# A change to a kernel

A Trainium2 kernel in Tile for eight cores. Each change is traced through the code before it is run; then its result is given, and at the end why.

## The kernel

This version passes the check below.

~~~python
from contextlib import ExitStack
import concourse.bass as bass
import concourse.tile as tile
from concourse import mybir
BF = mybir.dt.bfloat16
F32 = mybir.dt.float32
ACT = mybir.ActivationFunctionType
ALU = mybir.AluOpType
AX = mybir.AxisListType
B, S, H, D = 4, 93, 16, 64
T = B * S
NO = 11
NB = 8 + NO
POOL_COPIES = (0, 1, 2, 5, 8)
SCATTER_AT = {9: (0,), 10: (1,), 11: (2,), 12: (3,), 13: (4,), 14: (5,), 15: (6,), 17: (7,), 19: (8,)}
COPY_AT = {6: (3,), 7: (4,), 9: (6, 5), 11: (8,), 12: (7,), 13: (9,), 15: (10,)}
NS = NB * 64
F16 = mybir.dt.float16
I32 = mybir.dt.int32
TT = 124
EPS = 1e-5
GROUPS = [list(range(8))]
def input_shard_spec():
    return {"x": (("core_a", "core_b", "hbm"), None, None)}
LIMIT = 40.0
def sync_dep(tc, inst, on, kind=mybir.DependencyClass.Sync):
    tc.add_manual_dep(inst.ins, on.ins.name, mybir.DependencyInfo(kind, mybir.DependencyReason.DATA), reason="order")
def kernel(tc, ins, outs):
    nc = tc.nc
    out = outs[0]
    with (
        tc.sbuf_pool(name="w", bufs=1) as wp,
        tc.sbuf_pool(name="s", bufs=1) as sp,
    ):
        es = ExitStack()
        ep = es.enter_context(tc.sbuf_pool(name="e", bufs=1))
        x = ins["x"]
        xs = ep.tile([94, B, 320], BF, name="xs")
        nc.vector.memset(xs[64:94, :, 240:320], 0.0)
        nc.sync.dma_start(out=xs[0:93, :, :], in_=x[:, 0:372, :].rearrange("b (j f) d -> j b (f d)", f=4))
        CH = [(0, 107), (107, 107), (214, 106)]
        w1 = ep.tile([107, 3, 2, 256], BF, name="w1")
        W1 = ins["L0_tok_W1"].rearrange("(h r) n -> r h n", h=2)
        vec = ep.tile([4, 256], BF, name="vec")
        w2 = ep.tile([128, 2, 256], BF, name="w2")
        for c, (o, n) in enumerate(CH):
            (nc.sync if c == 1 else nc.scalar).dma_start(out=w1[0:n, c, :, :], in_=W1[o:o + n])
        nc.scalar.dma_start(out=xs[93:94, :, 0:240], in_=x[:, 372:375, :].rearrange("b f d -> b (f d)").unsqueeze(0))
        nc.sync.dma_start(out=w2[:], in_=ins["L0_tok_W2"].rearrange("(k p) n -> p k n", p=128))
        nc.scalar.preload_act_table_set("natural_log_exp_and_others")
        wqk = ep.tile([128, 2, 2, 1024], BF, name="wqk")
        wqkv = ep.tile([128, 3, 16, 2, 64], BF, name="wqkv")
        wo = wp.tile([128, 8, 256], BF, name="wo")
        rw = wp.tile([128, 2, 8], BF, name="rw")
        up0 = wp.tile([128, 2, 1024], BF, name="up0")
        dn0 = wp.tile([128, 8, 256], BF, name="dn0")
        wr = wp.tile([128, 8, 4096], BF, name="wr")
        for i in range(3):
            nc.sync.dma_start(out=wqkv[:, i].rearrange("p h k d -> p h (k d)"),
                              in_=ins["L0_attn_kernel"][i].rearrange("h (p k) d -> p h (k d)", k=2))
        def late_loads(after):
            wov = ins["L0_attn_WO"][0].rearrange("(d p two) m -> two d p m", two=2, p=8)
            ds = [nc.sync.dma_start(out=wo[t * 64:(t + 1) * 64, :, :], in_=wov[t]) for t in range(2)]
            ds.append(nc.sync.dma_start(out=rw[:], in_=ins["L0_ffn_router_w"].rearrange("(k p) e -> p k e", p=128)))
            for e in range(9):
                us = ins["L0_ffn_shared_up"][0] if e == 0 else ins["L0_ffn_routed_up"][e - 1]
                dd = ins["L0_ffn_shared_down"][0] if e == 0 else ins["L0_ffn_routed_down"][e - 1]
                ds.append(nc.sync.dma_start(out=up0[:] if e == 0 else wr[:, e - 1, 0:2048].rearrange("p (k f) -> p k f", k=2),
                                            in_=us.rearrange("(k p) f -> p k f", p=128)))
                ds.append(nc.sync.dma_start(out=dn0[:] if e == 0 else wr[:, e - 1, 2048:4096].rearrange("p (k m) -> p k m", k=8),
                                            in_=dd.rearrange("(k p) m -> p k m", p=128)))
            for d in ds:
                sync_dep(tc, d, after)
        identf = wp.tile([128, 128], F32, name="identf")
        nc.gpsimd.memset(identf[:], 0.0)
        nc.gpsimd.affine_select(out=identf[:], in_=identf[:], compare_op=ALU.not_equal, fill=1.0, base=0,
                                pattern=[[-1, 128]], channel_multiplier=1)
        for i, nm in enumerate(["L0_tok_b1", "L0_tok_b2", "L0_tok_gamma", "L0_tok_beta"]):
            nc.gpsimd.dma_start(out=vec[i:i + 1, :], in_=ins[nm].rearrange("(a p) -> a p", a=1))
        ident = wp.tile([128, 128], BF, name="ident")
        nc.vector.tensor_copy(ident[:], identf[:])
        ones = wp.tile([128, 128], BF, name="ones")
        nc.vector.memset(ones[:], 1.0)
        onesm = wp.tile([128, 128], BF, name="onesm")
        nc.vector.memset(onesm[:], 1.0 / 256)
        onesf = wp.tile([128, 1], F32, name="onesf")
        nc.vector.memset(onesf[:], 1.0)
        onesff = wp.tile([128, 128], F32, name="onesff")
        nc.vector.memset(onesff[:], 1.0)
        mhalf = wp.tile([128, 2], F32, name="mhalf")
        nc.vector.memset(mhalf[:], -0.5)
        epsc = wp.tile([128, 1], F32, name="epsc")
        nc.vector.memset(epsc[:], EPS)
        seli = wp.tile([32, 4], I32, name="seli")
        nc.gpsimd.iota(seli[:], [[-1, 4]], base=4, channel_multiplier=1)
        sel = wp.tile([32, 4], F32, name="sel")
        nc.vector.tensor_scalar(out=seli[:], in0=seli[:], scalar1=3, scalar2=None, op0=ALU.bitwise_and)
        nc.vector.tensor_scalar(out=sel[:], in0=seli[:], scalar1=0.0, scalar2=0.125, op0=ALU.is_equal, op1=ALU.mult)
        iotaS = wp.tile([128, NS], F16, name="iotaS")
        io8 = wp.tile([128, 8], F32, name="io8")
        io64 = wp.tile([128, 5], F32, name="io64")
        iob = wp.tile([1, NO], F32, name="iob")
        tri = wp.tile([128, 128], BF, name="tri")
        v = ep.tile([93, B, 16, 65], BF, name="v")
        def more_constants():
            nc.gpsimd.memset(v[:, :, :, 64:65], 1.0)
            nc.gpsimd.iota(iotaS[:], [[1, NS]], base=0, channel_multiplier=0, allow_small_or_imprecise_dtypes=True)
            nc.gpsimd.iota(io8[:], [[1, 8]], base=0, channel_multiplier=0, allow_small_or_imprecise_dtypes=True)
            nc.gpsimd.iota(io64[:], [[64, 5]], base=64, channel_multiplier=0, allow_small_or_imprecise_dtypes=True)
            nc.gpsimd.iota(iob[:], [[1, NO]], base=7, channel_multiplier=0, allow_small_or_imprecise_dtypes=True)
            nc.gpsimd.memset(tri[:], 1.0)
            nc.gpsimd.affine_select(out=tri[:], in_=tri[:], compare_op=ALU.is_gt, fill=0.0, base=0,
                                    pattern=[[1, 128]], channel_multiplier=-1)
        more_constants()
        wsq = ep.tile([128, 2], F32, name="wsq")
        junk = ep.tile([128, 2048], BF, name="junk")
        xT = ep.tile([107, 3, B, 94], BF, name="xT")
        hT = ep.tile([128, 2, T], F32, name="hT")
        hhi = sp.tile([128, 2, T], BF, name="hhi")
        hlo = sp.tile([128, 2, T], BF, name="hlo")
        xn = sp.tile([128, 2, T], BF, name="xn")
        with tc.psum_pool(name="p1", bufs=1) as pp:
            pwm = pp.tile([128, 128], F32, name="pwm")
            def warm(n, after=None):
                for _ in range(n):
                    mm = nc.tensor.matmul(pwm[:], ones[:], ones[:], start=True, stop=True)
                    if after is not None:
                        sync_dep(tc, mm, after)
            warm(42)
            for c, (o, n) in enumerate(CH):
                pt = pp.tile([107, B, 94], BF, name="pt", bufs=2)
                for b in range(B):
                    nc.tensor.transpose(pt[0:n, b, :], xs[:, b, o:o + n], ident[0:94, 0:94])
                (nc.vector.tensor_copy if c != 1 else nc.scalar.copy)(xT[0:n, c, :, :], pt[0:n, :, :])
            pv = pp.tile([128, 4, 4], BF, name="pv", tag="sm")
            for m in range(2):
                nc.tensor.transpose(pv[:, m, :], vec[:, m * 128:(m + 1) * 128], ident[0:4, 0:4])
                nc.tensor.transpose(pv[:, 2 + m, :], vec[:, m:256:2], ident[0:4, 0:4])
            vecT = sp.tile([128, 4, 4], F32, name="vecT")
            nc.vector.tensor_copy(vecT[:], pv[:])
            h1f = ep.tile([128, 2, T], F32, name="h1f")
            h1h = ep.tile([128, 2, T], BF, name="h1h")
            h1l = ep.tile([128, 2, T], BF, name="h1l")
            for m in range(2):
                ph = pp.tile([128, T], F32, name="ph", bufs=2)
                i = 0
                for c, (o, n) in enumerate(CH):
                    for hf in range(2):
                        nc.tensor.matmul(ph[:].rearrange("p (b s) -> p b s", b=B),
                                         w1[0:n, c, hf, m * 128:(m + 1) * 128],
                                         xT[0:n, c, :, hf:hf + 93], start=i == 0, stop=i == 5)
                        i += 1
                nc.scalar.activation(h1f[:, m, :], ph[:], ACT.Relu, bias=vecT[:, m, 0:1])
                nc.vector.tensor_copy(h1h[:, m, :], h1f[:, m, :])
                nc.vector.tensor_tensor(h1l[:, m, :], h1f[:, m, :], h1h[:, m, :], ALU.subtract)
            h2 = ep.tile([128, 2, T], F32, name="h2")
            st6 = ep.tile([128, 2, 6], F32, name="st6")
            mv = ep.tile([128, 2, 2], F32, name="mv")
            msm = ep.tile([128, 2], F32, name="msm")
            phs = [pp.tile([128, T], F32, name="ph", bufs=2) for m in range(2)]
            for m in range(2):
                ph = phs[m]
                i = 0
                for src in (h1h, h1l):
                    for k in range(2):
                        mm = nc.tensor.matmul(ph[:], w2[:, k, m:256:2], src[:, k, :], start=i == 0, stop=i == 3)
                        i += 1
                rl = nc.scalar.activation(h2[:, m, :], ph[:], ACT.Relu, bias=vecT[:, 2 + m, 1:2])
                nc.vector.bn_stats(st6[:, m, :], h2[:, m, :])
                nc.vector.bn_aggr(mv[:, m, :], st6[:, m, :])
            nc.vector.tensor_tensor(msm[:], mv[:, :, 0], mv[:, :, 0], ALU.mult)
            nc.vector.tensor_tensor(mv[:, :, 1], mv[:, :, 1], msm[:], ALU.add)
            ps4 = pp.tile([4, 128], F32, name="ps4", tag="sm")
            nc.tensor.transpose(ps4[:], mv[:].rearrange("p a b -> p (a b)"), identf[:])
            mine = ep.tile([4, 128], F32, name="mine")
            mi = nc.vector.tensor_copy(mine[:], ps4[:])
            every = ep.tile([32, 128], F32, name="every")
            with tc.collective(replica_groups=GROUPS, shared_outs=[every[:]], sems=1) as cc:
                (recv,) = cc.sems
                inc = cc.remote_dma_broadcast_einops(every[:], mine[:], remote_sem=recv, repeat="R p f -> S (R p) f")
                cc.wait_inc(recv, inc, acquire=[every[:]])
            for i in range(2):
                for k in range(2):
                    cpy = nc.vector.tensor_copy(wqk[:, i, k, :].rearrange("p (h d) -> p h d", d=64), wqkv[:, i, :, k, :])
                    sync_dep(tc, cpy, mi, mybir.DependencyClass.NoSync)
            for i in range(2):
                sq = nc.scalar.activation(junk[:], wqkv[:, i].rearrange("p h k d -> p (h k d)"), ACT.Square, accum_out=wsq[:, i:i + 1])
                sync_dep(tc, sq, rl, mybir.DependencyClass.NoSync)
            warm(14, after=mi)
            pg = pp.tile([128, 2, 2], F32, name="pg", tag="sm")
            nc.tensor.matmul(pg[:].rearrange("p a b -> p (a b)"), every[:], sel[:], start=True, stop=True)
            g = ep.tile([128, 2, 2], F32, name="g")
            gi = nc.vector.tensor_copy(g[:], pg[:])
            late_loads(gi)
            warm(38, after=gi)
            var = ep.tile([128, 2], F32, name="var")
            ab = ep.tile([128, 2, 2], F32, name="ab")
            nc.vector.tensor_tensor(var[:], g[:, :, 0], g[:, :, 0], ALU.mult)
            nc.vector.tensor_tensor(var[:], g[:, :, 1], var[:], ALU.subtract)
            nc.scalar.activation(var[:], var[:], ACT.Ln, bias=epsc[:])
            nc.scalar.activation(var[:], var[:], ACT.Exp, scale=-0.5)
            nc.vector.tensor_tensor(ab[:, 0, :], var[:], vecT[:, 2:4, 2], ALU.mult)
            nc.vector.tensor_tensor(ab[:, 1, :], g[:, :, 0], ab[:, 0, :], ALU.mult)
            nc.vector.tensor_tensor(ab[:, 1, :], vecT[:, 2:4, 3], ab[:, 1, :], ALU.subtract)
            hsq = ep.tile([128, 2, T], BF, name="hsq")
            for m in range(2):
                nc.vector.tensor_scalar(out=hhi[:, m, :], in0=h2[:, m, :], scalar1=ab[:, 0, m:m + 1], scalar2=ab[:, 1, m:m + 1],
                                        op0=ALU.mult, op1=ALU.add)
            nc.scalar.activation(hsq[:, 0, :], h2[:, 0, :], ACT.Square, scale=ab[:, 0, 0:1], bias=ab[:, 1, 0:1])
            nc.vector.tensor_tensor(hsq[:, 1, :], hhi[:, 1, :], hhi[:, 1, :], ALU.mult)
            for m in range(2):
                if m == 0:
                    nc.scalar.activation(hT[:, m, :], h2[:, m, :], ACT.Identity, scale=ab[:, 0, m:m + 1], bias=ab[:, 1, m:m + 1])
                else:
                    nc.vector.tensor_scalar(out=hT[:, m, :], in0=h2[:, m, :], scalar1=ab[:, 0, m:m + 1], scalar2=ab[:, 1, m:m + 1],
                                            op0=ALU.mult, op1=ALU.add)
                nc.gpsimd.tensor_tensor(hlo[:, m, :], hT[:, m, :], hhi[:, m, :], ALU.subtract)
            pm = pp.tile([128, T], F32, name="pm")
            pq = pp.tile([128, T], F32, name="pq")
            for k in range(2):
                nc.tensor.matmul(pm[:], onesm[:], hhi[:, k, :], start=k == 0, stop=k == 1)
            for k in range(2):
                hq = nc.tensor.matmul(pq[:], onesm[:], hsq[:, k, :], start=k == 0, stop=k == 1)
            warm(34, after=hq)
            msq = ep.tile([128, T], F32, name="msq")
            rstd = ep.tile([128, T], F32, name="rstd")
            rstdb = ep.tile([128, T], BF, name="rstdb")
            cen = ep.tile([128, 2, T], BF, name="cen")
            HV = [slice(0, 186), slice(186, 372)]
            for hs in HV:
                nc.scalar.activation(msq[:, hs], pm[:, hs], ACT.Square)
                nc.vector.tensor_tensor(rstd[:, hs], pq[:, hs], msq[:, hs], ALU.subtract)
                nc.scalar.activation(rstd[:, hs], rstd[:, hs], ACT.Ln, bias=epsc[:])
                nc.scalar.activation(rstdb[:, hs], rstd[:, hs], ACT.Exp, scale=-0.5)
            for m in range(2):
                nc.vector.tensor_tensor(cen[:, m, :], hT[:, m, :], pm[:], ALU.subtract)
            for hs in HV:
                nc.vector.tensor_tensor(xn[:, :, hs], cen[:, :, hs], rstdb[:, hs].unsqueeze(1).broadcast_to([128, 2, 186]), ALU.mult)
        flag = sp.tile([1, 1], I32, name="flag")
        acc = sp.tile([128, 3, 256], F32, name="acc")
        ob = sp.tile([128, 3, 256], BF, name="ob")
        xfb = sp.tile([128, 3, 256], BF, name="xfb")
        xTh = sp.tile([128, 2, T], BF, name="xTh")
        lg = sp.tile([124, 3, 8], F32, name="lg")
        m8 = sp.tile([124, 3, 8], F32, name="m8")
        ix = sp.tile([124, 3, 8], mybir.dt.uint32, name="ix")
        def attn_tiles():
            return (ep.tile([128, 2, 8, T], BF, name="qk"), ep.tile([93, B, 1024], BF, name="an"), ep.tile([128, 8, T], BF, name="attnT"),
                    ep.tile([128, 3, 256], F32, name="xf"), ep.tile([128, 2, T], BF, name="xTl"))
        qk, an, attnT, xf, xTl = attn_tiles()
        with tc.psum_pool(name="p2", bufs=1) as pp:
            def attn_pv(b, q, pT):
                for hv in range(2):
                    po = pp.tile([93, 2, 2, 65], F32, name="po", tag="A", bufs=3)
                    for j in range(2):
                        for par in range(2):
                            jj = q * 4 + hv * 2 + j
                            nc.tensor.matmul(po[:, j, par, :], pT[:, par, hv * 2 + j, :], v[:, b, jj * 2 + par, :], start=True, stop=True)
                    rc = ep.tile([93, 4], F32, name="rc", bufs=2)
                    pf = po[:].rearrange("p a b c -> p (a b) c")
                    nc.vector.reciprocal(rc[:], pf[:, :, 64])
                    h0 = q * 8 + hv * 4
                    nc.vector.tensor_tensor(an[:, b, h0 * 64:h0 * 64 + 256].rearrange("p (h d) -> p h d", d=64), pf[:, :, 0:64],
                                            rc[:].unsqueeze(2).broadcast_to([93, 4, 64]), ALU.mult)
            def attn_tr(b):
                pt = pp.tile([128, 8, 94], BF, name="pt", tag="x", bufs=1)
                for p in range(8):
                    nc.tensor.transpose(pt[:, p, 0:93], an[:, b, p * 128:(p + 1) * 128], ident[0:93, 0:93])
                nc.scalar.copy(attnT[:, :, b * S:(b + 1) * S], pt[:, :, 0:93])
            m2s, r2s, phs2 = {}, {}, {}
            def ln2_mm(t):
                ts = slice(t * TT, (t + 1) * TT)
                ph = phs2[t] = pp.tile([124, 256], F32, name="ph", tag="A", bufs=3)
                for src in (hhi, hlo):
                    for m in range(2):
                        nc.tensor.matmul(ph[:, m:256:2], src[:, m, ts], ident[:], start=src is hhi and m == 0, stop=False)
                for p in range(8):
                    nc.tensor.matmul(ph[:], attnT[:, p, ts], wo[:, p, :], start=False, stop=p == 7)
            def ln2_stats(t):
                s6 = ep.tile([124, 6], F32, name="s6", bufs=2)
                m2 = m2s[t] = ep.tile([124, 2], F32, name="m2", bufs=3)
                r2 = r2s[t] = ep.tile([124, 1], F32, name="r2", bufs=3)
                nc.vector.bn_stats(s6[:], phs2[t][:])
                nc.vector.bn_aggr(m2[:], s6[:])
                nc.vector.tensor_scalar(out=r2[:], in0=m2[:, 1:2], scalar1=EPS, scalar2=None, op0=ALU.add)
                nc.gpsimd.tensor_tensor(r2[:], r2[:], mhalf[0:124, 0:1], ALU.pow)
            def ln2_xf(t):
                nc.vector.tensor_scalar(out=xf[0:124, t, :], in0=phs2[t][:], scalar1=m2s[t][:, 0:1], scalar2=r2s[t][:],
                                        op0=ALU.subtract, op1=ALU.mult)
                nc.scalar.copy(acc[0:124, t, :], phs2[t][:])
                nc.gpsimd.tensor_tensor(acc[0:124, t, :], acc[0:124, t, :], xf[0:124, t, :], ALU.add)
            def ln2_tr(t):
                ts = slice(t * TT, (t + 1) * TT)
                px = pp.tile([128, 2, TT], F32, name="px", tag="x", bufs=1)
                for k in range(2):
                    nc.tensor.transpose(px[:, k, :], xf[0:124, t, k * 128:(k + 1) * 128], identf[0:124, 0:124])
                nc.scalar.copy(xTh[:, :, ts], px[:])
                nc.vector.tensor_tensor(xTl[:, :, ts], px[:], xTh[:, :, ts], ALU.subtract)
                nc.scalar.copy(xfb[0:124, t, :], xf[0:124, t, :])
            def ln2_lg(t):
                ts = slice(t * TT, (t + 1) * TT)
                pl = pp.tile([124, 8], F32, name="pl", tag="A", bufs=3)
                i = 0
                for src in (xTh, xTl):
                    for k in range(2):
                        nc.tensor.matmul(pl[:], src[:, k, ts], rw[:, k, :], start=i == 0, stop=i == 3)
                        i += 1
                nc.vector.tensor_copy(lg[:, t, :], pl[:])
                nc.vector.max(m8[:, t, :], lg[:, t, :])
                nc.vector.max_index(ix[:, t, :], m8[:, t, :], lg[:, t, :])
            def project_qk():
                for j in range(8):
                    for i in range(2):
                        pq = pp.tile([128, T], F32, name="pq", tag="A", bufs=3)
                        for k in range(2):
                            nc.tensor.matmul(pq[:], wqk[:, i, k, j * 128:(j + 1) * 128], xn[:, k, :], start=k == 0, stop=k == 1)
                        (nc.vector.tensor_copy if i else nc.scalar.copy)(qk[:, i, j, :], pq[:])
            project_qk()
            def v_half(b, j):
                pq = pp.tile([93, 512], F32, name="pvv", tag="A", bufs=3)
                for k in range(2):
                    nc.tensor.matmul(pq[:], xn[:, k, b * S:(b + 1) * S], wqkv[:, 2, 8 * j:8 * j + 8, k, :], start=k == 0, stop=k == 1)
                (nc.vector.tensor_copy if j else nc.scalar.copy)(v[:, b, 8 * j:8 * j + 8, 0:64], pq[:].rearrange("p (h d) -> p h d", d=64))
            lastexp = [None]
            scl = ep.tile([128, 1], F32, name="scl")
            def scores(b, q):
                bs = slice(b * S, (b + 1) * S)
                ps = pp.tile([93, 2, 512], F32, name="ps", bufs=2)
                for j in range(4):
                    for par in range(2):
                        rs = slice(par * 64, par * 64 + 64)
                        nc.tensor.matmul(ps[:, par, j * 93:j * 93 + 93], qk[rs, 1, q * 4 + j, bs], qk[rs, 0, q * 4 + j, bs],
                                         start=True, stop=True)
                pT = ep.tile([93, 2, 4, 93], BF, name="pT", bufs=3)
                lastexp[0] = nc.scalar.activation(pT[:].rearrange("p a b c -> p a (b c)"), ps[:, :, 0:372], ACT.Exp, scale=scl[0:93, :])
                return pT
            pw = pp.tile([128, 2], F32, name="pw", tag="x", bufs=1)
            nc.tensor.matmul(pw[:], onesff[:], wsq[:], start=True, stop=True)
            nrm = ep.tile([128, 2], F32, name="nrm")
            nc.vector.tensor_copy(nrm[:], pw[:])
            nc.vector.tensor_tensor(nrm[:, 0:1], nrm[:, 0:1], nrm[:, 1:2], ALU.mult)
            nc.vector.tensor_scalar(out=scl[:], in0=nrm[:, 0:1], scalar1=(LIMIT * 256 / 1.05) ** 2, scalar2=1.0 / 65536,
                                    op0=ALU.is_le, op1=ALU.mult)
            nc.vector.tensor_scalar(out=flag[:], in0=nrm[0:1, 0:1], scalar1=(LIMIT * 256 / 1.05) ** 2, scalar2=None, op0=ALU.is_gt)
            fl = nc.values_load(flag[0:1, 0:1], min_val=0, max_val=1, skip_runtime_bounds_check_because="the comparison writes 0 or 1")
            pTs = {}
            for i in range(8):
                b, q = i // 2, i % 2
                pTs[i] = scores(b, q)
                v_half(b, q)
                if i in (3, 5, 7):
                    attn_tr(b - 1)
                if 1 <= i < 7:
                    attn_pv((i - 1) // 2, (i - 1) % 2, pTs.pop(i - 1))
            pre = nc.scalar.preload_act_table_set("gelu_and_others")
            sync_dep(tc, pre, lastexp[0], mybir.DependencyClass.NoSync)
            with tc.manual_schedule(engines={mybir.EngineType.PE, mybir.EngineType.Activation, mybir.EngineType.DVE, mybir.EngineType.Pool}):
                def fill(n):
                    pf = pp.tile([93, 2, 512], F32, name="ps", bufs=2)
                    for _ in range(n):
                        nc.tensor.matmul(pf[:, 0, 0:128], ones[:, 0:93], ones[:], start=True, stop=True)
                attn_pv(3, 0, pTs.pop(6))
                attn_pv(3, 1, pTs.pop(7))
                ln2_mm(0)
                ln2_stats(0)
                attn_tr(3)
                ln2_mm(1)
                ln2_stats(1)
                ln2_xf(0)
                ln2_mm(2)
                ln2_tr(0)
                ln2_stats(2)
                ln2_xf(1)
                fill(6)
                ln2_lg(0)
                ln2_tr(1)
                ln2_xf(2)
                fill(6)
                ln2_lg(1)
                ln2_tr(2)
                fill(10)
                ln2_lg(2)
        es.close()
        ep = es.enter_context(tc.sbuf_pool(name="f", bufs=1))
        nc.gpsimd.memset(ob[96:128, :, :], 0.0)
        with tc.psum_pool(name="p4", bufs=1) as pp:
            es2 = ExitStack()
            ET = mybir.EngineType
            es2.enter_context(tc.manual_schedule(engines={ET.PE, ET.Activation, ET.DVE, ET.Pool}))
            gs = ep.tile([128, 8, T], BF, name="gs")
            def shared_up(f):
                pu = pp.tile([128, 512], F32, name="pu", tag="u", bufs=2)
                for k in range(2):
                    nc.tensor.matmul(pu[:, 0:T], up0[:, k, f * 128:(f + 1) * 128], xTh[:, k, :], start=k == 0, stop=k == 1)
                nc.scalar.activation(gs[:, f, :], pu[:, 0:T], ACT.Gelu)
            for f in range(4):
                shared_up(f)
            ixf = ep.tile([124, 3, 2], F32, name="ixf")
            nc.vector.tensor_copy(ixf[:], ix[:, :, 0:2])
            oh = ep.tile([124, 3, 2, 8], F32, name="oh")
            nc.vector.tensor_tensor(oh[:], io8[0:124, :].unsqueeze(1).unsqueeze(1).broadcast_to([124, 3, 2, 8]),
                                    ixf[:].unsqueeze(3).broadcast_to([124, 3, 2, 8]), ALU.is_equal)
            mk = ep.tile([124, 3, 8], BF, name="mk")
            nc.vector.tensor_tensor(mk[:], oh[:, :, 0, :], oh[:, :, 1, :], ALU.add)
            pc = pp.tile([128, 8], F32, name="pc", tag="d", bufs=2)
            for t in range(3):
                nc.tensor.matmul(pc[:], ones[0:124, :], mk[:, t, :], start=t == 0, stop=t == 2)
            pq = pp.tile([124, 3, 8], F32, name="pq", tag="d", bufs=2)
            nc.tensor.matmul(pq[:], tri[0:124, 0:124], mk[:], start=True, stop=False)
            nc.tensor.matmul(pq[:, 1, :], ones[0:124, 0:124], mk[:, 0, :], start=False, stop=False)
            nc.tensor.matmul(pq[:, 2, :], ones[0:124, 0:124], mk[:, 0, :], start=False, stop=False)
            nc.tensor.matmul(pq[:, 2, :], ones[0:124, 0:124], mk[:, 1, :], start=False, stop=True)
            for f in range(4, 8):
                shared_up(f)
            cmp = ep.tile([128, 8, 5], F32, name="cmp")
            nc.vector.tensor_tensor(cmp[:], pc[:].unsqueeze(2).broadcast_to([128, 8, 5]),
                                    io64[:].unsqueeze(1).broadcast_to([128, 8, 5]), ALU.is_gt)
            nb = ep.tile([128, 8], F32, name="nb")
            nc.vector.tensor_reduce(nb[:], cmp[:], AX.X, ALU.add)
            ni = ep.tile([128, 8], F32, name="ni")
            en = ep.tile([128, 8], F32, name="en")
            nc.vector.tensor_tensor_scan(en[:], onesf[:].broadcast_to([128, 8]), nb[:], 7.0, ALU.mult, ALU.add)
            nc.vector.tensor_tensor(ni[:], nb[:], io8[:], ALU.add)
            st = ep.tile([128, 8], F32, name="st")
            nc.vector.tensor_tensor(st[:], en[:], ni[:], ALU.subtract)
            sb = ep.tile([124, 3, 8], F32, name="sb")
            nc.vector.scalar_tensor_tensor(out=sb[:], in0=pq[:], scalar=64.0,
                                           in1=st[0:124, :].unsqueeze(1).broadcast_to([124, 3, 8]), op0=ALU.is_ge, op1=ALU.mult)
            nc.vector.tensor_tensor(sb[:], sb[:], io8[0:124, :].unsqueeze(1).broadcast_to([124, 3, 8]), ALU.add)
            nc.vector.scalar_tensor_tensor(out=sb[:], in0=sb[:], scalar=64.0, in1=pq[:], op0=ALU.mult, op1=ALU.add)
            nc.vector.tensor_tensor(oh[:], oh[:], sb[:].unsqueeze(2).broadcast_to([124, 3, 2, 8]), ALU.mult)
            sl = ep.tile([124, 3, 2], F32, name="sl")
            nc.vector.tensor_reduce(sl[:], oh[:], AX.X, ALU.add)
            pa = [pp.tile([124, 256], F32, name=f"pa{t}", tag="o", bufs=3) for t in range(3)]
            for t in range(3):
                for f in range(8):
                    nc.tensor.matmul(pa[t][:], gs[:, f, t * TT:(t + 1) * TT], dn0[:, f, :], start=f == 0, stop=False)
            G = ep.tile([124, 3, NS], BF, name="G")
            xg = ep.tile([128, 2, NS], BF, name="xg")
            PARTS = [(0, 256, 256), (256, 256, 256), (512, 704, 352)]
            def one_hot(part, t):
                o, n, _ = PARTS[part]
                ga = ep.tile([124, 704], BF, name="ga", bufs=2)
                gb = ep.tile([124, 704], BF, name="gb", bufs=2)
                nc.vector.tensor_scalar(out=ga[:, 0:n], in0=iotaS[0:124, o:o + n], scalar1=sl[:, t, 0:1], scalar2=None, op0=ALU.is_equal)
                nc.vector.tensor_scalar(out=gb[:, 0:n], in0=iotaS[0:124, o:o + n], scalar1=sl[:, t, 1:2], scalar2=None, op0=ALU.is_equal)
                nc.vector.tensor_tensor(G[:, t, o:o + n], ga[:, 0:n], gb[:, 0:n], ALU.add)
            def gather(o, n, w):
                for oc in range(o, o + n, w):
                    for m in range(2):
                        pg = pp.tile([128, 512], F32, name="pg", tag="d", bufs=2)
                        for t in range(3):
                            nc.tensor.matmul(pg[:, 0:w], xfb[0:124, t, m * 128:(m + 1) * 128], G[:, t, oc:oc + w], start=t == 0, stop=t == 2)
                        (nc.vector.tensor_copy if m else nc.scalar.copy)(xg[:, m, oc:oc + w], pg[:, 0:w])
            for part in range(2):
                for t in range(3):
                    one_hot(part, t)
                gather(*PARTS[part])
            ce = ep.tile([1, NO, 8], F32, name="ce")
            nc.vector.tensor_tensor(ce[:], iob[:].unsqueeze(2).broadcast_to([1, NO, 8]),
                                    en[0:1, :].unsqueeze(1).broadcast_to([1, NO, 8]), ALU.is_ge)
            be = ep.tile([1, NO], F32, name="be")
            nc.vector.tensor_reduce(be[:], ce[:], AX.X, ALU.add)
            bi = ep.tile([1, NO], I32, name="bi")
            nc.vector.tensor_scalar(out=bi[:], in0=be[:], scalar1=7.0, scalar2=None, op0=ALU.min)
            ex = ep.tile([124, 3, 8], F32, name="ex")
            dn_ = ep.tile([124, 3, 8], F32, name="dn_")
            sm = ep.tile([124, 3], F32, name="sm")
            gt = ep.tile([124, 3, 2], F32, name="gt")
            nc.vector.tensor_tensor(ex[:], m8[:], m8[:, :, 0:1].broadcast_to([124, 3, 8]), ALU.subtract)
            nc.scalar.activation(ex[:], ex[:], ACT.Tanh, scale=0.5)
            ab2 = ep.tile([124, 3, 2], F32, name="ab2")
            def gate_lines_setup():
                nc.vector.tensor_scalar(out=dn_[:], in0=ex[:], scalar1=-1.0, scalar2=1.0, op0=ALU.mult, op1=ALU.add)
                nc.vector.reciprocal(dn_[:], dn_[:])
                nc.vector.scalar_tensor_tensor(out=ex[:], in0=ex[:], scalar=1.0, in1=dn_[:], op0=ALU.add, op1=ALU.mult)
                nc.vector.tensor_reduce(sm[:], ex[:], AX.X, ALU.add)
                nc.vector.reciprocal(sm[:], sm[:])
                nc.vector.tensor_tensor(gt[:], ex[:, :, 0:2], sm[:].unsqueeze(2).broadcast_to([124, 3, 2]), ALU.mult)
                dl = ep.tile([124, 3, 2], F32, name="dl")
                nc.vector.tensor_tensor(dl[:, :, 0], sl[:, :, 1], sl[:, :, 0], ALU.subtract)
                nc.vector.tensor_tensor(dl[:, :, 1], gt[:, :, 1], gt[:, :, 0], ALU.subtract)
                nc.vector.reciprocal(dl[:, :, 0], dl[:, :, 0])
                nc.vector.tensor_tensor(ab2[:, :, 0], dl[:, :, 0], dl[:, :, 1], ALU.mult)
                nc.vector.tensor_tensor(ab2[:, :, 1], ab2[:, :, 0], sl[:, :, 0], ALU.mult)
                nc.vector.tensor_tensor(ab2[:, :, 1], gt[:, :, 0], ab2[:, :, 1], ALU.subtract)
            Gg = ep.tile([124, 3, NS], BF, name="Gg")
            def gate_lines(i):
                o, n = ((0, 512), (512, 704))[i // 3]
                t = i % 3
                li = ep.tile([124, 704], BF, name="li", bufs=2)
                nc.scalar.activation(li[:, 0:n], iotaS[0:124, o:o + n], ACT.Identity, scale=ab2[:, t, 0:1], bias=ab2[:, t, 1:2])
                nc.vector.tensor_tensor(Gg[:, t, o:o + n], li[:, 0:n], G[:, t, o:o + n], ALU.mult)
            wbs = {}
            def copy_weights(o):
                onp = o in POOL_COPIES
                et, eng = (ET.Pool, nc.gpsimd) if onp else (ET.DVE, nc.vector)
                wc = ep.tile([128, 4096], BF, name="wcp" if onp else "wcv", bufs=3)
                _, (ev,) = nc.values_load_multi_w_load_instructions(
                    bi[0:1, o:o + 1], engines=[et], min_val=0, max_val=7,
                    skip_runtime_bounds_check_because="the value was clamped to 7 and counts from 0")
                eng.tensor_copy(wc[:], wr[:, ev, :])
                wbs[o] = wc
            g1s, yTs = {}, {}
            def weights(b):
                return wr[:, b, :] if b < 8 else wbs[b - 8][:]
            def block_up(b):
                wb = weights(b)
                pu = pp.tile([128, 8, 64], F32, name="pub", tag="u", bufs=2)
                for f in range(8):
                    for k in range(2):
                        nc.tensor.matmul(pu[:, f, :], wb[:, k * 1024 + f * 128:k * 1024 + (f + 1) * 128], xg[:, k, b * 64:b * 64 + 64],
                                         start=k == 0, stop=k == 1)
                g1s[b] = ep.tile([128, 8, 64], BF, name="g1", bufs=3)
                nc.scalar.activation(g1s[b][:], pu[:], ACT.Gelu)
            def block_down(b):
                wb = weights(b)
                pd = pp.tile([128, 2, 64], F32, name="pd", tag="d", bufs=2)
                for m in range(2):
                    for f in range(8):
                        nc.tensor.matmul(pd[:, m, :], wb[:, 2048 + f * 256 + m * 128:2048 + f * 256 + (m + 1) * 128], g1s[b][:, f, :],
                                         start=f == 0, stop=f == 7)
                if b % 2 == 0:
                    yTs[b // 2] = ep.tile([128, 2, 128], BF, name="yT", bufs=6)
                nc.vector.tensor_copy(yTs[b // 2][:, :, b % 2 * 64:b % 2 * 64 + 64], pd[:])
            def scatter(i):
                n = min(128, NS - i * 128)
                pt = pp.tile([128, 5, 128], BF, name="pt", tag="x", bufs=1)
                for t in range(3):
                    nc.tensor.transpose(pt[0:n, t, 0:TT], Gg[:, t, i * 128:i * 128 + n], ident[0:124, 0:124])
                for m in range(2):
                    nc.tensor.transpose(pt[0:n, 3 + m, :], yTs[i][:, m, 0:n], ident[:])
                ST = ep.tile([128, 3, TT], BF, name="ST", bufs=3)
                nc.scalar.copy(ST[0:n], pt[0:n, 0:3, 0:TT])
                y = ep.tile([128, 2, 128], BF, name="y", bufs=3)
                nc.vector.tensor_copy(y[0:n], pt[0:n, 3:5, :])
                return ST, y
            def combine(i, STy):
                ST, y = STy
                n = min(128, NS - i * 128)
                for t in range(3):
                    nc.tensor.matmul(pa[t][:], ST[0:n, t, :], y[0:n].rearrange("p a b -> p (a b)"), start=False, stop=i == 9)
            for o in POOL_COPIES[0:3]:
                copy_weights(o)
            ys = {}
            for b in range(NB + 1):
                if b < NB:
                    block_up(b)
                if b == 5:
                    gather(*PARTS[2])
                if b >= 1:
                    block_down(b - 1)
                if b < 3:
                    one_hot(2, b)
                if b == 3:
                    gate_lines_setup()
                for i in list(ys):
                    combine(i, ys.pop(i))
                for i in SCATTER_AT.get(b, ()):
                    ys[i] = scatter(i)
                if 5 <= b < 11:
                    gate_lines(b - 5)
                for o in COPY_AT.get(b, ()):
                    copy_weights(o)
            ys[9] = scatter(9)
            for i in (8, 9):
                combine(i, ys.pop(i))
            for t in range(3):
                nc.vector.tensor_tensor(ob[0:124, t, :], pa[t][:], acc[0:124, t, :], ALU.add)
            es2.close()
        es.close()
        with tc.If(fl > 0):
            ep = es.enter_context(tc.sbuf_pool(name="z", bufs=1))
            with tc.psum_pool(name="pz", bufs=1) as pp:
                wqk = ep.tile([128, 2, 2, 1024], BF, name="wqk")
                wqkv = ep.tile([128, 3, 16, 2, 64], BF, name="wqkv")
                v = ep.tile([93, B, 16, 65], BF, name="v")
                nc.vector.memset(v[:, :, :, 64:65], 1.0)
                qk, an, attnT, xf, xTl = attn_tiles()
                for i in range(3):
                    nc.sync.dma_start(out=wqkv[:, i].rearrange("p h k d -> p h (k d)"),
                                      in_=ins["L0_attn_kernel"][i].rearrange("h (p k) d -> p h (k d)", k=2))
                for i in range(2):
                    for k in range(2):
                        nc.vector.tensor_copy(wqk[:, i, k, :].rearrange("p (h d) -> p h d", d=64), wqkv[:, i, :, k, :])
                project_qk()
                for b in range(B):
                    bs = slice(b * S, (b + 1) * S)
                    for q in range(2):
                        v_half(b, q)
                    for q in range(2):
                        ps = pp.tile([93, 2, 512], F32, name="ps", bufs=2)
                        mx = ep.tile([93, 2, 4], F32, name="mx")
                        pe = ep.tile([93, 2, 4, 93], BF, name="pe")
                        for j in range(4):
                            for par in range(2):
                                rs = slice(par * 64, par * 64 + 64)
                                nc.tensor.matmul(ps[:, par, j * 93:j * 93 + 93], qk[rs, 0, q * 4 + j, bs], qk[rs, 1, q * 4 + j, bs],
                                                 start=True, stop=True)
                        nc.vector.tensor_reduce(mx[:], ps[:, :, 0:372].rearrange("p a (b c) -> p a b c", c=93), AX.X, ALU.max)
                        nc.vector.tensor_scalar(out=mx[:], in0=mx[:], scalar1=-1.0 / 65536, scalar2=None, op0=ALU.mult)
                        for par in range(2):
                            for j in range(4):
                                nc.scalar.activation(pe[:, par, j, :], ps[:, par, j * 93:j * 93 + 93], ACT.Exp, scale=1.0 / 65536,
                                                     bias=mx[:, par, j:j + 1])
                        pt = pp.tile([93, 8, 94], BF, name="fpt", tag="x", bufs=1)
                        pT = ep.tile([93, 2, 4, 93], BF, name="pT", bufs=2)
                        for par in range(2):
                            for j in range(4):
                                nc.tensor.transpose(pt[:, par * 4 + j, 0:93], pe[:, par, j, :], ident[0:93, 0:93])
                        for par in range(2):
                            nc.vector.tensor_copy(pT[:, par, :, :], pt[:, par * 4:par * 4 + 4, 0:93])
                        attn_pv(b, q, pT)
                    attn_tr(b)
                for t in range(3):
                    ln2_mm(t)
                    ln2_stats(t)
                    ln2_xf(t)
                    ln2_tr(t)
                    ln2_lg(t)
                ixf = ep.tile([124, 3, 2], F32, name="ixf")
                nc.vector.tensor_copy(ixf[:], ix[:, :, 0:2])
                oh = ep.tile([124, 3, 2, 8], F32, name="oh")
                nc.vector.tensor_tensor(oh[:], io8[0:124, :].unsqueeze(1).unsqueeze(1).broadcast_to([124, 3, 2, 8]),
                                        ixf[:].unsqueeze(3).broadcast_to([124, 3, 2, 8]), ALU.is_equal)
                gd = ep.tile([124, 3, 8], F32, name="gd")
                ex = ep.tile([124, 3, 8], F32, name="ex")
                sm = ep.tile([124, 3], F32, name="sm")
                nc.vector.tensor_tensor(gd[:], oh[:, :, 0, :], oh[:, :, 1, :], ALU.add)
                nc.vector.tensor_tensor(ex[:], lg[:], m8[:, :, 0:1].broadcast_to([124, 3, 8]), ALU.subtract)
                nc.scalar.activation(ex[:], ex[:], ACT.Exp)
                nc.vector.tensor_reduce(sm[:], ex[:], AX.X, ALU.add)
                nc.vector.reciprocal(sm[:], sm[:])
                nc.vector.tensor_tensor(gd[:], gd[:], ex[:], ALU.mult)
                nc.vector.tensor_tensor(gd[:], gd[:], sm[:].unsqueeze(2).broadcast_to([124, 3, 8]), ALU.mult)
                for e in range(9):
                    wu = up0[:].rearrange("p k f -> p (k f)") if e == 0 else wr[:, e - 1, 0:2048]
                    wd = dn0[:].rearrange("p f m -> p (f m)") if e == 0 else wr[:, e - 1, 2048:4096]
                    g1 = ep.tile([128, 8, T], BF, name="g1", bufs=2)
                    for f in range(8):
                        pu = pp.tile([128, 2, 512], F32, name="ps", bufs=2)
                        for k in range(2):
                            nc.tensor.matmul(pu[:, 0, 0:T], wu[:, k * 1024 + f * 128:k * 1024 + (f + 1) * 128], xTh[:, k, :],
                                             start=k == 0, stop=k == 1)
                        nc.scalar.activation(g1[:, f, :], pu[:, 0, 0:T], ACT.Gelu)
                    for t in range(3):
                        pd = pp.tile([124, 256], F32, name="pd", tag="A", bufs=3)
                        for f in range(8):
                            nc.tensor.matmul(pd[:], g1[:, f, t * TT:(t + 1) * TT], wd[:, f * 256:(f + 1) * 256], start=f == 0, stop=f == 7)
                        if e == 0:
                            nc.vector.tensor_tensor(acc[0:124, t, :], pd[:], acc[0:124, t, :], ALU.add)
                        else:
                            nc.vector.scalar_tensor_tensor(out=(ob if e == 8 else acc)[0:124, t, :], in0=pd[:], scalar=gd[:, t, e - 1:e],
                                                           in1=acc[0:124, t, :], op0=ALU.mult, op1=ALU.add)
            es.close()
        allo = sp.tile([128, 8, 768], BF, name="allo")
        with tc.collective(replica_groups=GROUPS, shared_outs=[allo[:]], sems=1) as cc:
            (recv,) = cc.sems
            inc = cc.remote_dma_broadcast_einops(allo[:], ob[:].rearrange("p a b -> p (a b)"), remote_sem=recv, repeat="R p f -> S p R f")
            cc.wait_inc(recv, inc, acquire=[allo[:]])
        ov = out.rearrange("b s d -> (b s) d").rearrange("(r i p) d -> p r i d", p=124, i=3)
        nc.sync.dma_start(out=ov[:, 0:4], in_=allo[0:124, 0:4, :].rearrange("p r (i d) -> p r i d", i=3))
        nc.scalar.dma_start(out=ov[:, 4:8], in_=allo[0:124, 4:8, :].rearrange("p r (i d) -> p r i d", i=3))
~~~

## The check

Each version is built for the chip and then run in the instruction-level simulator with its race detector on. The run must end, and the outputs must be finite and agree with the reference within bounds. A version can fail by a data race, a semaphore race, a deadlock, NaN or inf, wrong values, a read of memory that it has not written, or a refusal by the build. The simulator fills memory that was never written with NaN and refuses most reads of bytes that still belong to an earlier tile. Tile gives a tile its slot at its first write; tiles of one tag take their slots in the order in which the code first writes them, while other ready work may be reordered; a deadlock over slots is found when the kernel is built. The race detector takes semaphore waits and drains, with what follows from them, as order. Queue order serves between TensorE's matmuls and transposes, except in the row-tile case below; on another engine it does not order a compute instruction's write after an earlier compute instruction's read, whatever the distance. It also counts as data races, when nothing orders them, two engines on one PSUM bank and 32-partition quadrant, reads included; two matmuls from different row tiles of one tiling mode into one bank and quadrant; and two Pool instructions in which different Q7 cores both read or both write the same 16 partitions, the cores being counted from each operand's start partition. A wait on an engine's compute instruction covers its earlier compute instructions. Most reads of SBUF or PSUM bytes last written under another tensor's name are refused, padding included.

## Change 1, to the kernel above

~~~diff
--- before.py
+++ after.py
@@ -12,7 +12,7 @@
 NO = 11
 NB = 8 + NO
 POOL_COPIES = (0, 1, 2, 5, 8)
-SCATTER_AT = {9: (0,), 10: (1,), 11: (2,), 12: (3,), 13: (4,), 14: (5,), 15: (6,), 17: (7,), 19: (8,)}
+SCATTER_AT = {10: (0,), 11: (1,), 12: (2,), 13: (3,), 14: (4,), 15: (5,), 16: (6,), 17: (7,), 19: (8,)}
 COPY_AT = {6: (3,), 7: (4,), 9: (6, 5), 11: (8,), 12: (7,), 13: (9,), 15: (10,)}
 NS = NB * 64
 F16 = mybir.dt.float16
@@ -45,7 +45,9 @@
         w2 = ep.tile([128, 2, 256], BF, name="w2")
         for c, (o, n) in enumerate(CH):
             (nc.sync if c == 1 else nc.scalar).dma_start(out=w1[0:n, c, :, :], in_=W1[o:o + n])
-        nc.scalar.dma_start(out=xs[93:94, :, 0:240], in_=x[:, 372:375, :].rearrange("b f d -> b (f d)").unsqueeze(0))
+        nc.sync.dma_start(out=xs[93:94, :, 0:240], in_=x[:, 372:375, :].rearrange("b f d -> b (f d)").unsqueeze(0))
+        for i, nm in enumerate(["L0_tok_b1", "L0_tok_b2", "L0_tok_gamma", "L0_tok_beta"]):
+            (nc.scalar if i < 2 else nc.sync).dma_start(out=vec[i:i + 1, :], in_=ins[nm].rearrange("(a p) -> a p", a=1))
         nc.sync.dma_start(out=w2[:], in_=ins["L0_tok_W2"].rearrange("(k p) n -> p k n", p=128))
         nc.scalar.preload_act_table_set("natural_log_exp_and_others")
         wqk = ep.tile([128, 2, 2, 1024], BF, name="wqk")
@@ -75,8 +77,6 @@
         nc.gpsimd.memset(identf[:], 0.0)
         nc.gpsimd.affine_select(out=identf[:], in_=identf[:], compare_op=ALU.not_equal, fill=1.0, base=0,
                                 pattern=[[-1, 128]], channel_multiplier=1)
-        for i, nm in enumerate(["L0_tok_b1", "L0_tok_b2", "L0_tok_gamma", "L0_tok_beta"]):
-            nc.gpsimd.dma_start(out=vec[i:i + 1, :], in_=ins[nm].rearrange("(a p) -> a p", a=1))
         ident = wp.tile([128, 128], BF, name="ident")
         nc.vector.tensor_copy(ident[:], identf[:])
         ones = wp.tile([128, 128], BF, name="ones")
@@ -344,10 +344,12 @@
             nc.vector.tensor_scalar(out=flag[:], in0=nrm[0:1, 0:1], scalar1=(LIMIT * 256 / 1.05) ** 2, scalar2=None, op0=ALU.is_gt)
             fl = nc.values_load(flag[0:1, 0:1], min_val=0, max_val=1, skip_runtime_bounds_check_because="the comparison writes 0 or 1")
             pTs = {}
+            v_half(0, 0)
             for i in range(8):
                 b, q = i // 2, i % 2
                 pTs[i] = scores(b, q)
-                v_half(b, q)
+                if i < 7:
+                    v_half((i + 1) // 2, (i + 1) % 2)
                 if i in (3, 5, 7):
                     attn_tr(b - 1)
                 if 1 <= i < 7:
@@ -358,7 +360,7 @@
                 def fill(n):
                     pf = pp.tile([93, 2, 512], F32, name="ps", bufs=2)
                     for _ in range(n):
-                        nc.tensor.matmul(pf[:, 0, 0:128], ones[:, 0:93], ones[:], start=True, stop=True)
+                        nc.tensor.matmul(pf[:, 0, :], ones[:, 0:93], wqk[:, 0, 0, 0:512], start=True, stop=True)
                 attn_pv(3, 0, pTs.pop(6))
                 attn_pv(3, 1, pTs.pop(7))
                 ln2_mm(0)
@@ -368,17 +370,20 @@
                 ln2_stats(1)
                 ln2_xf(0)
                 ln2_mm(2)
-                ln2_tr(0)
                 ln2_stats(2)
                 ln2_xf(1)
-                fill(6)
+                fill(3)
+                ln2_tr(0)
+                fill(1)
+                ln2_xf(2)
                 ln2_lg(0)
+                fill(2)
                 ln2_tr(1)
-                ln2_xf(2)
-                fill(6)
+                fill(1)
                 ln2_lg(1)
+                fill(2)
                 ln2_tr(2)
-                fill(10)
+                fill(2)
                 ln2_lg(2)
         es.close()
         ep = es.enter_context(tc.sbuf_pool(name="f", bufs=1))
@@ -437,25 +442,24 @@
                     nc.tensor.matmul(pa[t][:], gs[:, f, t * TT:(t + 1) * TT], dn0[:, f, :], start=f == 0, stop=False)
             G = ep.tile([124, 3, NS], BF, name="G")
             xg = ep.tile([128, 2, NS], BF, name="xg")
-            PARTS = [(0, 256, 256), (256, 256, 256), (512, 704, 352)]
+            PARTS = [(0, 256), (256, 256), (512, 704)]
             def one_hot(part, t):
-                o, n, _ = PARTS[part]
+                o, n = PARTS[part]
                 ga = ep.tile([124, 704], BF, name="ga", bufs=2)
                 gb = ep.tile([124, 704], BF, name="gb", bufs=2)
                 nc.vector.tensor_scalar(out=ga[:, 0:n], in0=iotaS[0:124, o:o + n], scalar1=sl[:, t, 0:1], scalar2=None, op0=ALU.is_equal)
                 nc.vector.tensor_scalar(out=gb[:, 0:n], in0=iotaS[0:124, o:o + n], scalar1=sl[:, t, 1:2], scalar2=None, op0=ALU.is_equal)
                 nc.vector.tensor_tensor(G[:, t, o:o + n], ga[:, 0:n], gb[:, 0:n], ALU.add)
-            def gather(o, n, w):
-                for oc in range(o, o + n, w):
-                    for m in range(2):
-                        pg = pp.tile([128, 512], F32, name="pg", tag="d", bufs=2)
-                        for t in range(3):
-                            nc.tensor.matmul(pg[:, 0:w], xfb[0:124, t, m * 128:(m + 1) * 128], G[:, t, oc:oc + w], start=t == 0, stop=t == 2)
-                        (nc.vector.tensor_copy if m else nc.scalar.copy)(xg[:, m, oc:oc + w], pg[:, 0:w])
+            def gather(oc, w):
+                for m in range(2):
+                    pg = pp.tile([128, 512], F32, name="pg", tag="d", bufs=2)
+                    for t in range(3):
+                        nc.tensor.matmul(pg[:, 0:w], xfb[0:124, t, m * 128:(m + 1) * 128], G[:, t, oc:oc + w], start=t == 0, stop=t == 2)
+                    (nc.vector.tensor_copy if m else nc.scalar.copy)(xg[:, m, oc:oc + w], pg[:, 0:w])
             for part in range(2):
                 for t in range(3):
                     one_hot(part, t)
-                gather(*PARTS[part])
+            gather(0, 256)
             ce = ep.tile([1, NO, 8], F32, name="ce")
             nc.vector.tensor_tensor(ce[:], iob[:].unsqueeze(2).broadcast_to([1, NO, 8]),
                                     en[0:1, :].unsqueeze(1).broadcast_to([1, NO, 8]), ALU.is_ge)
@@ -470,13 +474,15 @@
             nc.vector.tensor_tensor(ex[:], m8[:], m8[:, :, 0:1].broadcast_to([124, 3, 8]), ALU.subtract)
             nc.scalar.activation(ex[:], ex[:], ACT.Tanh, scale=0.5)
             ab2 = ep.tile([124, 3, 2], F32, name="ab2")
-            def gate_lines_setup():
+            def gates_a():
                 nc.vector.tensor_scalar(out=dn_[:], in0=ex[:], scalar1=-1.0, scalar2=1.0, op0=ALU.mult, op1=ALU.add)
                 nc.vector.reciprocal(dn_[:], dn_[:])
                 nc.vector.scalar_tensor_tensor(out=ex[:], in0=ex[:], scalar=1.0, in1=dn_[:], op0=ALU.add, op1=ALU.mult)
+            def gates_b():
                 nc.vector.tensor_reduce(sm[:], ex[:], AX.X, ALU.add)
                 nc.vector.reciprocal(sm[:], sm[:])
                 nc.vector.tensor_tensor(gt[:], ex[:, :, 0:2], sm[:].unsqueeze(2).broadcast_to([124, 3, 2]), ALU.mult)
+            def gates_c():
                 dl = ep.tile([124, 3, 2], F32, name="dl")
                 nc.vector.tensor_tensor(dl[:, :, 0], sl[:, :, 1], sl[:, :, 0], ALU.subtract)
                 nc.vector.tensor_tensor(dl[:, :, 1], gt[:, :, 1], gt[:, :, 0], ALU.subtract)
@@ -523,18 +529,23 @@
                 if b % 2 == 0:
                     yTs[b // 2] = ep.tile([128, 2, 128], BF, name="yT", bufs=6)
                 nc.vector.tensor_copy(yTs[b // 2][:, :, b % 2 * 64:b % 2 * 64 + 64], pd[:])
-            def scatter(i):
+            def scatter_g(i, pt):
                 n = min(128, NS - i * 128)
-                pt = pp.tile([128, 5, 128], BF, name="pt", tag="x", bufs=1)
                 for t in range(3):
                     nc.tensor.transpose(pt[0:n, t, 0:TT], Gg[:, t, i * 128:i * 128 + n], ident[0:124, 0:124])
+                ST = ep.tile([128, 3, TT], BF, name="ST", bufs=3)
+                nc.scalar.copy(ST[0:n], pt[0:n, 0:3, 0:TT])
+                return ST
+            def scatter_y(i, pt):
+                n = min(128, NS - i * 128)
                 for m in range(2):
                     nc.tensor.transpose(pt[0:n, 3 + m, :], yTs[i][:, m, 0:n], ident[:])
-                ST = ep.tile([128, 3, TT], BF, name="ST", bufs=3)
-                nc.scalar.copy(ST[0:n], pt[0:n, 0:3, 0:TT])
                 y = ep.tile([128, 2, 128], BF, name="y", bufs=3)
                 nc.vector.tensor_copy(y[0:n], pt[0:n, 3:5, :])
-                return ST, y
+                return y
+            def scatter(i):
+                pt = pp.tile([128, 5, 128], BF, name="pt", tag="x", bufs=1)
+                return scatter_g(i, pt), scatter_y(i, pt)
             def combine(i, STy):
                 ST, y = STy
                 n = min(128, NS - i * 128)
@@ -546,25 +557,30 @@
             for b in range(NB + 1):
                 if b < NB:
                     block_up(b)
-                if b == 5:
-                    gather(*PARTS[2])
+                if b == 1:
+                    gather(256, 256)
+                if b in (5, 7):
+                    gather(512 + (b - 5) * 176, 352)
                 if b >= 1:
                     block_down(b - 1)
                 if b < 3:
                     one_hot(2, b)
-                if b == 3:
-                    gate_lines_setup()
+                if 3 <= b < 6:
+                    (gates_a, gates_b, gates_c)[b - 3]()
                 for i in list(ys):
                     combine(i, ys.pop(i))
+                if b == NB - 1:
+                    pt9 = pp.tile([128, 5, 128], BF, name="pt9", tag="x", bufs=1)
+                    st9 = scatter_g(9, pt9)
                 for i in SCATTER_AT.get(b, ()):
                     ys[i] = scatter(i)
-                if 5 <= b < 11:
-                    gate_lines(b - 5)
+                if 6 <= b < 12:
+                    gate_lines(b - 6)
                 for o in COPY_AT.get(b, ()):
                     copy_weights(o)
-            ys[9] = scatter(9)
-            for i in (8, 9):
-                combine(i, ys.pop(i))
+            combine(8, ys.pop(8))
+            py9 = pp.tile([128, 5, 128], BF, name="py9", tag="u", bufs=2)
+            combine(9, (st9, scatter_y(9, py9)))
             for t in range(3):
                 nc.vector.tensor_tensor(ob[0:124, t, :], pa[t][:], acc[0:124, t, :], ALU.add)
             es2.close()
~~~

### Trace

1. The diff in order.
 - `SCATTER_AT`: scatters 0 to 6 move one trip later (6 goes from trip 15 to 16); 7 and 8 stay.
 - Start-up loads: the `xs[93:94]` load moves from scalar to sync. The four `vec` loads move from gpsimd to scalar (2) and sync (2), earlier in the code.
 - Attention loop: `v_half` runs one trip ahead of `scores` (tag A, tile `v`).
 - `fill`: 512 columns, rhs `wqk[:, 0, 0, 0:512]`, tag `ps`.
 - ln2 tail: reordered (tags A, x, ps).
 - `PARTS` and `gather`: pairs; gathers at setup, b=1, b=5 and b=7 (tag d).
 - Gates: three functions at b=3, 4, 5; `gate_lines` at b=6 to 11.
 - `scatter`: split into `scatter_g` and `scatter_y`; `pt9` (tag x) at b=18, `py9` (tag u) after the loop.

2. Scatter timing. Do `Gg` and `yTs` exist at each scatter? `gate_lines(b - 6)` writes columns 0:512 at b=6, 7, 8 and 512:1216 at b=9, 10, 11. Scatter 0 at b=10 reads columns 0:128 and blocks 0 and 1, all done. Scatter 3 at b=13 ends at column 512. Scatter 4 at b=14 starts at 512, and the last line was written at b=11. Scatter 6 at b=16 needs block 13, down at b=14. Scatter 7 at b=17 needs block 15, down at b=16. Scatter 8 at b=19 needs block 17, down at b=18. All producers precede.

3. `yT` has six slots, and the section is under `manual_schedule`, so a slot needed before its release in code order could deadlock. `yTs[6]` is first written by `block_down(12)` at b=13 and needs `yTs[0]`, last read by scatter 0 at b=10. `yTs[7]` at b=15 needs scatter 1 (b=11); `yTs[8]` at b=17 needs scatter 2 (b=12); `yTs[9]` at b=19 needs scatter 3 (b=13). Each release comes first.

4. The loads. `vec = ep.tile([4, 256], BF, name="vec")` stands above the new loop, so the name exists. The rows are disjoint, and the `vec` transposes read all four after waits that Tile makes. HWDGE cannot cast, as the Trainium skill's DMA page states; are the vectors bf16 in DRAM? Their declaration is not printed. `L0_tok_W1`, `L0_tok_W2`, `x` and `L0_ffn_router_w` all go into BF tiles from sync or scalar, so the other inputs of the set need no cast. Nothing printed makes these four different; a small doubt stays. The `xs[93:94, :, 0:240]` load only changes queue; its bytes are disjoint from the memset (columns 240:320) and from partitions 0:93.

5. `v_half` ahead. `v_half(0, 0)` precedes the loop; trips i=0 to 6 call (0,1), (1,0), (1,1), ... (3,1). That is all eight, none twice. `attn_pv(0,0)` at i=1 reads heads 0 to 7 of `v[:, 0]`, written before the loop; `attn_pv(2,1)` at i=6 reads what i=4 wrote. The last two attn_pv calls follow the loop. In tag A no tile waits on a later one: a `po` needs an earlier `v_half` and a `pT` from `scores`, which is in tag `ps`. `pT` keeps three slots: `scores(7)` needs the first five released, and `attn_pv` for 4 ran at i=5. Closed.

6. `fill`. `pf[:, 0, :]` is [93, 512] F32, 2048 bytes per partition, exactly one bank. lhsT is `ones[:, 0:93]`, K=128, and rhs is [128, 512] BF in SBUF, at the moving limit of 512. Who writes `wqk[:, 0, 0, :]`? The copy from `wqkv[:, i, :, k, :]` with i=0, k=0, all 1024 columns. Pool "e" is open until `es.close()` after the last fill. The rebinding of `wqk` inside `tc.If` comes after every call of `fill`. Each call takes a `ps` slot; `scores` tiles are released after their Exp and fill tiles have no readers. The fill's same-engine TensorE writes, all from one row tile, need no more.

7. ln2 tail, tag A with three slots. Code order of first writes: four `po`, ph0, ph1, ph2, pl0, pl1, pl2. pl0 in `ln2_lg(0)` can take ph0's slot, last read in `ln2_xf(0)`. pl1 can take ph1's, last read in `ln2_xf(1)`. `ln2_xf(2)` now stands before `ln2_lg(0)`, so ph2 is released even earlier. Tag x, one slot: attn_tr(3)'s `pt` is read by its scalar copy before px0; px0 is read by the scalar copy and DVE subtract inside `ln2_tr(0)`, before `ln2_tr(1)`.

8. Could the engines wait in a ring there? Pool order is pow 0, pow 1, add 0, pow 2, add 1, add 2. Add 0 needs DVE's xf 0 and ACT's acc copy, both earlier in code. DVE's xf 1 needs pow 1, ahead of add 0. `ln2_xf(2)` needs pow 2, traced in `ln2_stats(2)` before it. Every wait points backwards in code order, so a ring is impossible. `m2` and `r2` have three slots for three tiles.

9. Gathers. `gather(0, 256)` gives blocks 0 to 3. `gather(256, 256)` at b=1 gives 4 to 7, first used at b=4; its `G` part comes from `one_hot(1, t)` before the loop. At b=5: 512+0, width 352, columns 512 to 863. At b=7: 512+2*176=864, width 352, ending at 1216=NS. Block 8 is up at b=8; block 13 (832 to 895) spans both halves and is up at b=13. Part 2 of `G` is written at b=0 to 2. Width 352 F32 is 1408 bytes, inside a bank. Tag d: two `pg` and then `pd`, each evacuated in earlier code.

10. Gates. gates_a writes `ex` in place, gates_b makes `sm` and `gt`, gates_c makes `ab2` at b=5; `gate_lines(0)` reads `ab2` at b=6. No caller of `gate_lines_setup` or the triple form of `PARTS` remains.

11. Split scatter. In `scatter_g` ScalarE now reads `pt[0:n, 0:3, 0:TT]` before TensorE writes `pt[0:n, 3 + m, :]` in the same bank. Is that a bank conflict? Both are accesses to one tensor, and Tile serializes any same-bank pair of two engines within a tensor. So TensorE waits for the ScalarE copy, and the VectorE copy of `y` waits for those transposes. The Trainium skill's PSUM page makes overlap an error, so the wait costs time but keeps it correct. The transposes write even runs (124 and 128 bf16), and nothing accumulates in this bank.

12. `pt9` at b=18: `combine(7)` has popped, and scatter 7's `pt` was read at b=17. Gg columns 1152:1216 exist, n=64, and the copy reads only `[0:64, 0:3, 0:124]`, which was written. At b=19 scatter 8 takes the single x slot; pt9's only reader is the ST copy at b=18. `SCATTER_AT` has no 18, so pt9 meets no second tile in its trip. ST holds st9 and ST8, two of three slots.

13. `py9`: 5*128*2=1280 bytes, one bank of tag u, whose `pub` tiles were read by Gelu. `scatter_y` writes `[0:64, 3:5]` and reads the same; yTs[9] has columns 0:64 from `block_down(18)` at b=19. `combine(8, ...)` runs with stop false, `combine(9, ...)` last with stop true; both accumulate in `pa` with start false. Banks: u 2 + d 2 + o 3 + x 1 = 8.

14. Weighing. No fault was found. The riskiest new access is TensorE's write of `pt[0:n, 3 + m, :]` beside ScalarE's read of the same bank, closed by Tile's ordering within the tensor `pt`. The remaining doubt is the unprinted dtype of the `vec` inputs, which would be a build refusal. The forecast is a pass.

Verdict before the run: it passes the check (chance of passing: 90 in 100).

### Result

The version passed the check.

## Why change 1 passed

A near version deadlocked:

~~~text
concourse.bass_interp.DeadlockException: Deadlock detected!
Tile pt_2085 (needed by I-2086, InstMatmult from kernel.py::535) is waiting for a slot of tag 'x' of pool 'p4' (bufs=1); all of that tag's slots are held by pt9_2060.
If the tiles on a line above must be live at the same time, raise bufs= for their tag or give some of them another tag.
Core 0, ins I-2087, InstMatmult from kernel.py::535 deadlocked waiting for instruction I-2086, InstMatmult from kernel.py::535 to start in instruction I-2087
Core 0, ins I-2088, InstMatmult from kernel.py::535 deadlocked waiting for instruction I-2087, InstMatmult from kernel.py::535 to start in instruction I-2088
[cut]
~~~

From that version to this one:

~~~diff
--- before.py
+++ after.py
@@ -580,5 +580,6 @@
                     copy_weights(o)
             combine(8, ys.pop(8))
-            combine(9, (st9, scatter_y(9, pt9)))
+            py9 = pp.tile([128, 5, 128], BF, name="py9", tag="u", bufs=2)
+            combine(9, (st9, scatter_y(9, py9)))
             for t in range(3):
                 nc.vector.tensor_tensor(ob[0:124, t, :], pa[t][:], acc[0:124, t, :], ALU.add)
~~~

The place most likely to break is tag `x` of pool `p4`, which has `bufs=1`. At b=18 `pt9` takes its only slot; at b=19 `SCATTER_AT` calls `scatter(8)`, whose new `pt` needs that slot. It can be released only after the last access to `pt9`.

In this version that last access is the `nc.scalar.copy(ST[0:n], pt[0:n, 0:3, 0:TT])` inside `scatter_g(9, pt9)`, ahead of `scatter(8)` in code order. The second half goes elsewhere: `py9 = pp.tile([128, 5, 128], BF, name="py9", tag="u", bufs=2)` and `scatter_y(9, py9)`. Tag `u` holds only tiles already read by their Gelu.

The near version called `scatter_y(9, pt9)` after the loop, so `pt9` stayed live past `scatter(8)`. The message says exactly this: `pt_2085` waits for a slot of tag 'x' and "all of that tag's slots are held by pt9_2060". Under `manual_schedule` TensorE keeps code order, so the transposes of scatter 8 stand before the ones that would free `pt9`. The rule, a one-slot tag needs its holder's last access before the next tile's first write, comes from the message and the code.

On a chip. No chip run of this version is shown, and a pass in the simulator leaves that open.

The trace in hindsight. The trace reached the outcome for the right cause. Step 12 decided it: "pt9's only reader is the ST copy at b=18", with step 13 placing `py9` on tag `u`. Step 9's block numbers hold on recount: block b covers columns 64b to 64b+63, so block 8 is 512 to 575 and block 13 is 832 to 895, which does cross 864. The pass settles step 4's open doubt: the `vec` loads from scalar and sync were accepted by the build, though the declared dtype is still not printed. Step 11 rested on Tile ordering one tensor's same-bank accesses by two engines, and the detector reported no conflict there.

To carry over. When a PSUM tile's writing is split across loop trips under `manual_schedule`, check that its last access comes before the first write of the next tile in a `bufs=1` tag, or that the late half has a tile in another tag.
